# Gated recurrence with routed experts, followed by a selective-scan layer

A Trainium2 kernel in raw Bass, and a series of changes to it. Each change is traced through the code, then its result is given.

The kernel handles 4096 tokens as 32 tiles of 128, grouped into 8 chunks of 4 tiles. In layer 0 the vector engine computes per-tile means and variances, `pool` raises terms made from the variances to the power -0.5 into `rstd0` and `rr0`, and the vector engine scales `x_sb` with these columns for a gated recurrence and a router. `pool` also splits weights and biases into several parts (`wo_b`, `bias_b`), and scatters token rows by expert, so that the expert slots can be loaded, processed and scattered back. The second layer runs a state scan over the chunks, with PSUM banks handed out by `claim` and the `full` and `freed` semaphores. Each engine has its own instruction stream, and explicit semaphore waits order every handover between them.

## The inputs

The reference program's inputs, by name, type and shape:

~~~text
L0_attn_x: float32 [2, 2048, 256]
L0_attn_rms_w: float32 [256]
L0_attn_Wf_w: float32 [256, 256]
L0_attn_Wf_b: float32 [256]
L0_attn_Wzg_w: float32 [256, 256]
L0_attn_Wz_w: float32 [256, 256]
L0_attn_Wga_w: float32 [256, 256]
L0_attn_Wgb_w: float32 [256, 256]
L0_attn_Wout_w: float32 [256, 256]
L0_attn_Wout_b: float32 [256]
L0_ffn_Wr: float32 [256, 4]
L0_ffn_br: float32 [4]
L0_ffn_Wg: float32 [4, 256, 1024]
L0_ffn_Wu: float32 [4, 256, 1024]
L0_ffn_Wd: float32 [4, 1024, 256]
L1_attn_W_in: float32 [1024, 256]
L1_attn_conv_w: float32 [512, 4]
L1_attn_conv_b: float32 [512]
L1_attn_W_x: float32 [160, 512]
L1_attn_W_dt: float32 [512, 128]
L1_attn_b_dt: float32 [512]
L1_attn_A_log: float32 [512, 16]
L1_attn_D: float32 [512]
L1_attn_W_out: float32 [256, 512]
L1_attn_b_out: float32 [256]
L1_ffn_weight: float32 [256, 256]
L1_ffn_bias: float32 [256]
~~~

## The kernel

This version passes the check below. Parts that the changes do not touch are left out, as marked.

~~~python
from contextlib import ExitStack
import concourse.bass as bass
from concourse import mybir
P = 128
B, T, D = 2, 2048, 256
KB = D // P
TILES = B * T // P
TPC = 4
CH = TPC * P
CPB = T // CH
CHUNKS = B * CPB
TPB = T // P
S0 = 256
SB = S0 // P
NE, FF = 4, 1024
FB = FF // P
HALF = FF // 2
SLOTS = TILES + NE - 1
ROWS = SLOTS + 1
FILL = 3
WIDE = D + 2
TOKENS = B * T
XG_BUFS = 8
BW_TILE = 3
POST_BUFS = 4
DI, DS, DR, KC = 512, 16, 128, 4
DB = DI // P
XR = DR + 2 * DS
EPS = 1e-5
PARTS = 3
B_MIX, B_GATE, B_OUT = range(3)
# ... lines 32 to 36 left out
ALU = mybir.AluOpType
ACT = mybir.ActivationFunctionType
AX_X = mybir.AxisListType.X
PROJ_F, PROJ_ZG, PROJ_Z, PROJ_GA, PROJ_GB = range(5)
UNITS = DS * DB
STATE_BUFS = 4
DBU_BUFS = 3
DA_BUFS = 8
X_STEPS = DB + 2
SOFT_STEPS = 2 * DB
AHEAD = 3
POOL_SPREADS = (4, 7, 10, 11)
SPREAD_LEAD = 4
PE_X = (0, 1, 2, 3, 7, 8, 9, 10)
PE_G = (13, 14, 16, 19)
PE_DT = (23, 24, 25, 26)
PE_DL = (28, 34, 37, 41)
PE_BC = (28, 30, 31, 33)
PE_BT = 45
PE_DUT = (51, 53, 55, 56)
PE_Z = (51, 52, 53, 55, 57, 58, 60, 61)
PE_XN = (60, 62)
PE_YF = (21, 33, 34, 37)
PE_OUT = (38, 40, 42, 44, 46, 47, 49, 50)
PE_SKIP = (10, 11, 12, 13)
ACT_X = (6, 8, 12, 14)
ACT_SILU = 25
ACT_SOFT = (34, 38, 42, 44)
ACT_DUT = (56, 57, 58, 60)
ACT_YF = (29, 36, 39, 41)
DVE_CONV = (3, 4, 5, 6, 7, 8, 10, 11, 12, 13, 14, 15)
DVE_GATE = (8, 9, 10, 11)
DVE_DT = 27
DVE_DELTA = (32, 36, 40, 44)
DVE_BC = 34
DVE_BT = 48
DVE_Z = (53, 56, 59, 62)
DVE_RESULT = (45, 50)
DVE_XN = (61, 63)
POOL_DU = (6, 8, 9, 9)
POOL_RES = (11, 14)
SUM_AT = {(13, 0): 0, (13, 1): 4, (13, 2): 4, (13, 3): 4, (14, 0): 4, (14, 1): 5, (14, 2): 6, (14, 3): 6, (15, 0): 7,
          (15, 1): 8, (15, 2): 8, (15, 3): 8, (0, 0): 14, (0, 1): 14, (0, 2): 14, (0, 3): 15, (1, 0): 16, (1, 1): 17,
          (1, 2): 18, (1, 3): 18}
BANK_OF = {"X0": 0, "X1": 1, "X2": 0, "X3": 1, "G0": 0, "G1": 1, "DT": 0, "DL0": 0, "DL1": 0, "DL2": 0, "DL3": 0,
           "BT": 0, "DUT0": 0, "DUT1": 0, "DUT2": 0, "DUT3": 0, "XN0": 0, "XN1": 0, "YF0": 1, "YF1": 0, "YF2": 1,
           "YF3": 1, "BC": 1, "OUT0": 1, "OUT1": 1, "Z0": 1, "Z1": 1, "Z2": 1, "Z3": 1}
SUMS_AT = [[] for _ in range(UNITS)]
# ... lines 85 to 89 left out
CLAIMED = {"DT": PE_DT[0], "BC": PE_BC[0], "BT": PE_BT}
# ... lines 91 to 95 left out
JOBS = ("X0", "X1", "X2", "X3", "G0", "G1", "DT", "DL0", "DL1", "DL2", "DL3", "YF0", "YF1", "YF2", "YF3", "BC", "OUT0",
        "OUT1", "BT", "DUT0", "DUT1", "DUT2", "DUT3", "Z0", "Z1", "Z2", "Z3", "XN0", "XN1")
CLAIMS = sorted(JOBS, key=lambda name: CLAIMED[name])
FIRST_CLAIMS = {"X0": 0, "X1": 1, "X2": 2, "X3": 3, "Z0": 6, "Z1": 7, "Z2": 4, "Z3": 5, "DT": 0, "DL0": 1, "DL1": 2,
                "DL2": 3, "DL3": 0, "BC": 6, "BT": 7, "DUT0": 1, "DUT1": 2, "DUT2": 3, "DUT3": 0, "XN0": 6, "XN1": 7}
FIRST_TURN, BANK_A, BANK_B = -2, 6, 7
def claims_of(turn):
    if turn < 0:
        return tuple(FIRST_CLAIMS) if turn == -1 else ("XN0", "XN1")
    needs = {"G": turn < CHUNKS, "Y": 1 <= turn < CHUNKS, "O": 1 <= turn < CHUNKS, "XN": turn < CHUNKS - 2}
    return [name for name in CLAIMS if needs.get(name.rstrip("0123"), needs.get(name[0], turn < CHUNKS - 1))]
PLACE = {}
# ... lines 108 to 113 left out
def build(nc, a, out):
    with ExitStack() as ctx:
        def sem(name):
            return ctx.enter_context(nc.semaphore(name))
        def sb(stack, name, shape, dt=F32):
            return stack.enter_context(nc.sbuf_tensor(name, shape, dt))
        sorted_x = nc.dram_tensor("sorted_x", (ROWS * P, WIDE), F32).ap()
        c_rows = nc.dram_tensor("c_rows", (CHUNKS, DS, CH), F32).ap()
        x_mix = nc.dram_tensor("x_mix", (TOKENS, 2 * D), F32).ap()
        x1_xn = nc.dram_tensor("x1_xn", (TOKENS, 2 * D), F32).ap()
# ... lines 124 to 138 left out
        idx4 = sb(ctx, "idx4", [P, TPC], U32)
        neg_half = sb(ctx, "neg_half", [P, TILES])
        l0 = ExitStack()
        x_sb = sb(l0, "x_sb", [P, TILES, D])
# ... lines 143 to 154 left out
        var0 = sb(l0, "var0", [P, TILES])
        tmp0 = sb(l0, "tmp0", [P, 4, TILES])
        rstd0 = sb(l0, "rstd0", [P, TILES])
        rr0 = sb(l0, "rr0", [P, TILES])
        rt = sb(l0, "rt", [P, 8, TILES, NE])
        rs = sb(l0, "rs", [P, 8, TILES])
# ... lines 161 to 222 left out
        bank = [ctx.enter_context(nc.psum_tensor(f"bank{i}", [P, 512], F32)) for i in range(8)]
# ... lines 224 to 236 left out
        stats_ready = sem("stats_ready")
        rstd_ready = sem("rstd_ready")
        tile_stats = sem("tile_stats")
        xn_ready = sem("xn_ready")
# ... lines 241 to 323 left out
        def place(turn, name):
            return bank[PLACE[turn, name][0]]
        def wait_full(eng, turn, name):
            number, at = PLACE[turn, name]
            eng.wait_ge(full[number], at + 1)
        def wait_freed(eng, turn, name):
            number, at = PLACE[turn, name]
            eng.wait_ge(freed[number], at + 1)
        def is_full(ins, turn, name):
            ins.then_inc(full[PLACE[turn, name][0]], 1)
        def is_freed(ins, turn, name):
            ins.then_inc(freed[PLACE[turn, name][0]], 1)
        def unit(q, u):
            return UNITS * q + u
        block = ctx.enter_context(nc.Block())
        def wait_past(eng, semaphore, value):
            if not isinstance(value, int) or value > 0:
                eng.wait_ge(semaphore, value)
        @block.sync
        def _(sp):
# ... lines 344 to 365 left out
            def store_mixed(c):
                sp.wait_ge(mix_added, 2 * c + 2)
                sp.dma_start(x_mix_t[:, bass.ds(c * TPC, TPC), D:2 * D], mix_st).then_inc(mix_stored, 16)
            with sp.Fori(0, CHUNKS - 1) as c:
                store_mixed(c)
            def load(j):
                sp.dma_start(xg[:, j % XG_BUFS, :], sorted_x[j * P:(j + 1) * P, :]).then_inc(xg_loaded[j % XG_BUFS], 16)
# ... lines 373 to 380 left out
                gone = j - XG_BUFS
                sp.wait_ge(row_scattered[gone % POST_BUFS], 16 * (gone // POST_BUFS + 1))
                load(j)
            for j in range(SLOTS - POST_BUFS, SLOTS):
                sp.wait_ge(row_scattered[j % POST_BUFS], 16 * (j // POST_BUFS + 1))
            sp.sem_inc(layer0_done, 1)
            sp.wait_ge(layer0_done, 5)
            def tiles_of(c):
                lo = c % B * TPB + c // B * TPC
                return slice(lo, lo + TPC)
            def load_xn(c):
                if c > 0:
                    wait_full(sp, c - 3, "XN1")
                sp.dma_start(x_ld[:], x1_xn_t[:, tiles_of(c), D:2 * D]).then_inc(xn2_in, 16)
            def load_x1(c):
                wait_past(sp, out_ready, 2 * c)
                sp.dma_start(x1[:], x1_xn_t[:, tiles_of(c), 0:D]).then_inc(x1_in, 16)
            def store_chunk(c):
                sp.wait_ge(out_ready, 2 * c + 2)
                sp.dma_start(out[:, tiles_of(c), :], g_out[c % B][:]).then_inc(stored, 16)
            def store_c(c):
                wait_freed(sp, c - 1, "BC")
                sp.dma_start(c_rows[c:c + 1, :, :], bc_rows[DS:2 * DS, :]).then_inc(c_stored, 16)
            def load_c(q, m):
                sp.wait_ge(c_stored, 16 * q + 16)
                wait_past(sp, hc_ready, DS * q + 2 * m - 2)
                slot = 2 * m % STATE_BUFS
                src = c_rows[q:q + 1, 2 * m:2 * m + 2, :].broadcast_to([P, 2, CH])
                sp.dma_start(c_bc[:, slot:slot + 2, :], src).then_inc(c_loaded[m % 2], 16)
            load_xn(0)
            load_xn(1)
            store_c(0)
            for q in range(CHUNKS):
                for m in range(DS // 2):
                    load_c(q, m)
                    if m == 0 and q >= 2:
                        store_chunk(q - 2)
                    if m == 0 and q >= 1:
                        load_x1(q - 1)
                    if m == 1 and q + 2 < CHUNKS:
                        load_xn(q + 2)
                    if m == 4 and q + 1 < CHUNKS:
                        store_c(q + 1)
            store_chunk(CHUNKS - 2)
            load_x1(CHUNKS - 1)
            for i in range(TPC):
                at = tiles_of(CHUNKS - 1).start + i
                sp.wait_ge(tile_done, i + 1)
                sp.dma_start(out[:, at:at + 1, :], g_out[(CHUNKS - 1) % B][:, i:i + 1, :]).then_inc(stored, 16)
            sp.wait_ge(stored, 16 * (CHUNKS - 1 + TPC))
        @block.gpsimd
        def _(pool):
            pool.memset(empty[:, :, 0:D + 1], 0.0).then_inc(zero_set, 1)
            pool.memset(empty[:, :, D + 1:D + 2].bitcast(U32), TOKENS).then_inc(zero_set, 1)
            pool.memset(neg_half[:], -0.5).then_inc(set_done, 1)
            pool.memset(ones[:], 1.0).then_inc(set_done, 1)
            pool.memset(one[:], 1.0).then_inc(set_done, 1)
            pool.memset(ones_b[:], 1.0).then_inc(set_done, 1)
            pool.wait_ge(set_done, 4)
            steps = [0]
            def then(ins):
                steps[0] += 1
                ins.then_inc(split_step, 1)
                pool.wait_ge(split_step, steps[0])
            def split_output():
                pool.wait_ge(ld_w0, 32)
                then(pool.tensor_copy(wo_b[:, 0], wo_f[:]))
                then(pool.tensor_tensor(wo_r, wo_f[:], wo_b[:, 0], ALU.subtract))
                then(pool.tensor_copy(wo_b[:, 1], wo_r))
                then(pool.tensor_tensor(wo_r, wo_r, wo_b[:, 1], ALU.subtract))
                pool.tensor_copy(wo_b[:, 2], wo_r).then_inc(split_ready, 1)
            def split_biases():
                pool.wait_ge(ld_small, 16 * 4)
                biases, taken = bias_f[:, 0:3 * D].rearrange("p (b d) -> p b d", d=D), bias_f[:, 3 * D:]
                for k in range(PARTS - 1):
                    part, less = (bias_b[:, :, half, :] for half in range(2))
                    then(pool.tensor_copy(part, biases))
                    then(pool.tensor_tensor(less, part, taken[:, k:k + 1].unsqueeze(2).broadcast_to([PARTS, PARTS, D]),
                                            ALU.mult))
                    then(pool.tensor_tensor(biases, biases, less, ALU.add))
                for half in range(2):
                    pool.tensor_copy(bias_b[:, :, half, :], biases).then_inc(split_ready, 1)
            quarter = TILES // 4
            for k in range(4):
                part = slice(k * quarter, (k + 1) * quarter)
                pool.wait_ge(stats_ready, k // 2 + 1)
                pool.tensor_tensor(rstd0[:, part], tmp0[:, 0, part], neg_half[:, part], ALU.pow).then_inc(rstd_ready, 1)
                if k == 1:
                    split_output()
            pool.wait_ge(stats_ready, 3)
            pool.tensor_tensor(rr0[:], tmp0[:, 1, :], neg_half[:], ALU.pow).then_inc(rstd_ready, 1)
            split_biases()
            pool.wait_ge(zero_filled, 16 * (ROWS // FILL))
            with pool.Fori(0, CHUNKS) as c:
                pool.wait_ge(st_ready, c + 1)
                pool.sem_inc(pool_passed, 1)
                for i in range(TPC):
                    pool.indirect_dma_start(
                        sorted_x[:], bass.IndirectOffsetOnAxis(idx4[:, i:i + 1], 0), xn_st[:, i, :], None,
                    ).then_inc(scattered, 16)
            pool.wait_ge(scattered, 16 * TILES)
            def row_id(j):
                return bass.IndirectOffsetOnAxis(xg[:, j % XG_BUFS, D + 1:D + 2].bitcast(U32), 0)
            def fetch(j):
                pool.wait_ge(xg_loaded[j % XG_BUFS], 16 * (j // XG_BUFS + 1))
                if j >= POST_BUFS:
                    pool.wait_ge(x1_made, j - POST_BUFS + 1)
                pool.indirect_dma_start(xm_in[:, j % POST_BUFS, :], None, x_mix[:], row_id(j), bounds_check=TOKENS - 1,
                                        oob_is_err=False).then_inc(xm_fetched[j % POST_BUFS], 16)
            def rstd(j):
                u = j % POST_BUFS
                pool.wait_ge(var_ready, j + 1)
                pool.tensor_tensor(mv_e[:, u, 3:4], mv_e[:, u, 2:3], neg_half[:, 0:1], ALU.pow).then_inc(rstd1_ready, 1)
            def scatter(j):
                pool.wait_ge(row_ready, j + 1)
                pool.indirect_dma_start(x1_xn[:], row_id(j), row1[:, j % POST_BUFS, :], None, bounds_check=TOKENS - 1,
                                        oob_is_err=False).then_inc(row_scattered[j % POST_BUFS], 16)
            pool.wait_ge(mix_stored, 16 * CHUNKS)
            pool.wait_ge(x_copied, 16)
            for j in range(SLOTS + 2):
                if j < SLOTS:
                    fetch(j)
                if 1 <= j <= SLOTS:
                    rstd(j - 1)
                if j >= 2:
                    scatter(j - 2)
            pool.sem_inc(layer0_done, 1)
            pool.wait_ge(layer0_done, 5)
            def make_du(t, d):
                pool.wait_ge(xc_ready, DB * (t + 1) + DB)
                wait_freed(pool, t, f"DL{d}")
                pool.tensor_tensor(du[:, d, :], delta[(t + 1) % B][:, d, :], xc[:, d, :], ALU.mult).then_inc(du_ready, 1)
            def residual(q, h):
                o_st = g_out[q % B][:, 2 * h:2 * h + 2, :]
                wait_freed(pool, q + 1, f"OUT{h}")
                pool.wait_ge(x1_in, 16 * q + 16)
                pool.tensor_tensor(o_st, o_st, x1[:, 2 * h:2 * h + 2, :], ALU.add).then_inc(out_ready, 1)
            def spread_du(q, n):
                wait_past(pool, dbu_full, unit(q, DB * (n - DBU_BUFS) + DB))
                wait_freed(pool, q - 1, "DUT3")
                at = DS * q + n
                pool.tensor_tensor(dbuT[at % DBU_BUFS][:], duT[q % B][:],
                                   bT[q % B][:, :, n:n + 1].broadcast_to([P, TPC, DI]), ALU.mult).then_inc(dbuT_pool, 1)
            for d in range(DB):
                make_du(-1, d)
            def last_state(h):
                for d in range(DB // 2):
                    pool.wait_ge(scan_done, unit(CHUNKS - 1, DB * (DS - 1) + d + 1))
                    pool.wait_ge(c_loaded[1], 64 * CHUNKS)
                    pool.tensor_tensor(h[:, d, :], h[:, d, :], c_bc[:, STATE_BUFS - 1, :], ALU.mult).then_inc(part_pool, 1)
            for q in range(CHUNKS):
                for n in range(DS):
                    g = DS * q + n
                    h = hst[n % STATE_BUFS]
                    if g == CHUNKS * DS - 1:
                        last_state(h)
                        break
                    pool.wait_ge(scan_done, unit(q, DB * n + DB))
                    if q < CHUNKS - B:
                        pool.tensor_copy(carry1[q % B][:, n, :], h[:, :, CH - 1]).then_inc(carry_done, 1)
                    pool.wait_ge(c_loaded[n // 2 % 2], 64 * q + 16 * (n // 4 + 1))
                    if q < CHUNKS - B:
                        pool.wait_ge(carry_done, g + 1)
                    c = c_bc[:, n % STATE_BUFS, :].unsqueeze(1).broadcast_to([P, DB, CH])
                    pool.tensor_tensor(h[:], h[:], c, ALU.mult).then_inc(hc_ready, 1)
                    for d in range(DB):
                        if q + 1 < CHUNKS and POOL_DU[d] == n:
                            make_du(q, d)
                    if n + SPREAD_LEAD in POOL_SPREADS:
                        spread_du(q, n + SPREAD_LEAD)
                    if q >= 1 and n in POOL_RES:
                        residual(q - 1, POOL_RES.index(n))
            for i in range(TPC):
                o_st = g_out[(CHUNKS - 1) % B][:, i, :]
                pool.wait_ge(tile_gated, i + 1)
                pool.wait_ge(x1_in, 16 * CHUNKS)
                pool.tensor_tensor(o_st, o_st, x1[:, i, :], ALU.add).then_inc(tile_done, 1)
        @block.scalar
        def _(act):
            def turn_normed(c, u):
                wait_past(act, logits_made, c - 1)
                for k in range(KB):
                    act.wait_ge(xn_turned, KB * c + k + 1)
                    act.copy(normedT[u][:, k, :], bank[2 * u + k][:]).then_inc(xnT_ready, 1)
            def copy_logits(c, u):
                act.wait_ge(logits_made, c + 1)
                wait_past(act, logits_ready, c - 1)
                act.copy(logitsT[:, u, :], bank[4 + u][0:NE, :]).then_inc(logits_copied, 1)
# ... lines 569 to 573 left out
            def turn_inputs(c):
                for k in range(KB):
                    act.wait_ge(xr_turned, KB * c + k + 1)
                    wait_past(act, proj_ready, 10 * c)
                    act.activation(xT[:, k, :], bank[k][:], ACT.Copy, scale=cols0[:, k, 0:1]).then_inc(xrT_ready, 1)
# ... lines 579 to 601 left out
            def turn_in(j):
                if j == 0:
                    act.wait_ge(gated_ready, SB * (CHUNKS - 1) + 1)
                act.wait_ge(xg_turned, j + 1)
                act.copy(xgT, bank[0][:, 0:D]).then_inc(xgT_ready, 1)
            def gate(j, half):
                act.wait_ge(up_ready, 2 * j + half + 1)
                act.activation(silu_g[:, half, :], bank[1 + 2 * half][:], ACT.Silu).then_inc(silu_ready, 1)
            def turn_hidden(j, half):
                act.wait_ge(hid_turned, 2 * j + half + 1)
                act.copy(hidT[:, half * FB // 2:(half + 1) * FB // 2, :], bank[5 + half][:]).then_inc(hidT_ready, 1)
# ... lines 613 to 616 left out
            def silu_out(j):
                act.wait_ge(down_ready, j + 1)
                if j >= 2:
                    act.wait_ge(x1_made, j - 1)
                act.activation(ye[:, j % 2, :], bank[7][:, 0:D], ACT.Silu,
                               scale=xg[:, j % XG_BUFS, D:D + 1]).then_inc(ye_ready, 1)
# ... lines 623 to 655 left out
            def silu_conv(t, d):
                wait_past(act, skip_added, t + 1)
                wait_freed(act, t, f"X{d}")
                act.activation(xc[:, d, :], conv_y[:, d, :], ACT.Silu, bias=cols1[:, d, KC:KC + 1]).then_inc(xc_ready, 1)
            def silu_gate(t, h):
                wait_full(act, t, f"G{h}")
                wait_past(act, stored, 16 * (t - 1))
                is_freed(act.activation(g_out[t % B][:, 2 * h:2 * h + 2, :], place(t, f"G{h}")[:], ACT.Silu), t, f"G{h}")
            def silu_z(t):
                wait_freed(act, t - 1, "Z3")
                act.activation(zy[t % B][:], zy[t % B][:], ACT.Silu).then_inc(z_ready, 1)
            def turn_y(t, d):
                wait_full(act, t, f"YF{d}")
                if d == 0 and t + 1 < CHUNKS:
                    act.wait_ge(xc_ready, DB * (t + 1) + DB)
                is_freed(act.copy(y_fin[:, d, :], place(t, f"YF{d}")[:]), t, f"YF{d}")
# ... lines 672 to 680 left out
            def turn_du(t, d):
                wait_full(act, t, f"DUT{d}")
                is_freed(act.copy(duT[(t + 1) % B][:, :, d * P:(d + 1) * P],
                                  place(t, f"DUT{d}")[:].rearrange("p (t d) -> p t d", d=P)), t, f"DUT{d}")
# ... lines 685 to 711 left out
                               scale=bT[q % B][:, i, n:n + 1]).then_inc(dbuT_act, 1)
            def decay(q, u):
                n, d = divmod(u, DB)
                if u == 0:
                    wait_freed(act, q - 1, "DL3")
                at = unit(q, u)
                wait_past(act, scan_done, at - DA_BUFS + 1)
                act.activation(dA[:, at % DA_BUFS, :], delta[q % B][:, d, :], ACT.Exp,
                               scale=negA[:, d, n:n + 1]).then_inc(dA_ready, 1)
            act.wait_ge(scan_set, 3)
            for d in range(DB):
                x_half(-1, d)
            for d in range(DB):
                silu_conv(-1, d)
            act.preload_act_table_set("natural_log_exp_and_others")
            for d in range(DB):
                softplus(-1, d)
            for d in range(DB):
                turn_du(-1, d)
            for p in range(AHEAD):
                spread_du(0, p)
            for q in range(CHUNKS):
                for u in range(UNITS):
                    decay(q, u)
                    if u + AHEAD < UNITS:
                        spread_du(q, u + AHEAD)
                    elif q + 1 < CHUNKS:
                        spread_du(q + 1, u + AHEAD - UNITS)
                    slot(q, u)
            for i in range(TPC):
                act.wait_ge(tile_turned, i + 1)
                act.copy(y_fin[:, :, i * P:(i + 1) * P],
                         bank[i][:].rearrange("p (d t) -> p d t", t=P)).then_inc(tile_copied, 1)
        @block.vector
        def _(v):
            steps = [0]
            def then(ins):
                steps[0] += 1
                ins.then_inc(v0, 1)
                v.wait_ge(v0, steps[0])
            def tile_sums(c):
                v.wait_ge(ld_x[c], 16)
                for t in range(c * TPC, (c + 1) * TPC):
                    v.bn_stats(st0[:, t:t + 1, :], x_sb[:, t:t + 1, :]).then_inc(tile_stats, 1)
            def statistics(i):
                lo = i * TILES // 2
                part = slice(lo, lo + TILES // 2)
                v.wait_ge(tile_stats, lo + TILES // 2)
                me, qe, mo, qo = (st0[:, part, k] for k in (1, 2, 4, 5))
                mean, var = mean0[:, part], var0[:, part]
                diff, sq = tmp0[:, 2, part], tmp0[:, 3, part]
                then(v.tensor_tensor(mean, me, mo, ALU.add))
                then(v.tensor_scalar(mean, mean, 0.5, None, ALU.mult))
                then(v.tensor_tensor(diff, me, mo, ALU.subtract))
                then(v.scalar_tensor_tensor(diff, diff, 0.25, diff, ALU.mult, ALU.mult))
                then(v.tensor_tensor(sq, qe, qo, ALU.add))
                then(v.scalar_tensor_tensor(var, sq, 1.0 / D, diff, ALU.mult, ALU.add))
                v.tensor_scalar(tmp0[:, 0, part], var, EPS, None, ALU.add).then_inc(stats_ready, 1)
            def normed_tiles(c, u):
                wait_past(v, xn_turned, KB * (c - 1))
                for i in range(TPC):
                    t = c * TPC + i
                    v.tensor_scalar(normed_st[u][:, i, 0:D], x_sb[:, bass.ds(t, 1), :], mean0[:, bass.ds(t, 1)],
                                    rstd0[:, bass.ds(t, 1)], ALU.subtract, ALU.mult).then_inc(xn_ready, 1)
            half = CHUNKS // 2
            for c in range(half):
                tile_sums(c)
            statistics(0)
            tile_sums(half)
            for c in range(2):
                v.wait_ge(rstd_ready, 1)
                normed_tiles(c, c)
            for c in range(half + 1, CHUNKS):
                tile_sums(c)
            statistics(1)
            v.wait_ge(rstd_ready, 2)
            for c in range(2, half):
                normed_tiles(c, c % 2)
            v.wait_ge(rstd_ready, 3)
            for c in range(half, half + 2):
                normed_tiles(c, c % 2)
            v.wait_ge(rstd_ready, 4)
            then(v.tensor_tensor(tmp0[:, 2, :], rstd0[:], rstd0[:], ALU.mult))
            then(v.tensor_tensor(tmp0[:, 2, :], tmp0[:, 2, :], var0[:], ALU.mult))
            v.tensor_scalar(tmp0[:, 1, :], tmp0[:, 2, :], EPS, None, ALU.add).then_inc(stats_ready, 1)
            for c in range(half + 2, CHUNKS):
                normed_tiles(c, c % 2)
            v.wait_ge(rstd_ready, 5)
            then(v.tensor_tensor(rr0[:], rr0[:], rstd0[:], ALU.mult))
            def scaled_tiles(c):
                if isinstance(c, int) and c == 0:
                    v.wait_ge(xn_turned, KB * CHUNKS)
                wait_past(v, xr_turned, KB * c)
                for i in range(TPC):
                    t = c * TPC + i
                    ins = v.tensor_scalar(xr_st[:, i, :], x_sb[:, bass.ds(t, 1), :], mean0[:, bass.ds(t, 1)],
                                          rr0[:, bass.ds(t, 1)], ALU.subtract, ALU.mult)
                ins.then_inc(xr_ready, 1)
            scaled_tiles(0)
            def per_tile(x):
                return x.unsqueeze(2).broadcast_to([P, TILES, NE])
            def per_expert(x):
                return x.unsqueeze(1).broadcast_to([P, TILES, NE])
            br, prio = small[:, 0:NE], small[:, NE:2 * NE]
            steps128 = small[:, 2 * NE:2 * NE + TILES]
            slot_no = small[0:1, 2 * NE + TILES:2 * NE + TILES + SLOTS + 1]
            ids = small[:, 2 * NE + TILES + SLOTS + 1:]
            logits, shift, ex, eq, oh, tot, cum = (rt[:, k] for k in range(7))
            v.wait_ge(ld_small, 16 * 4)
            v.wait_ge(logits_ready, CHUNKS)
            then(v.tensor_tensor(logits, bank[7][:, 0:TILES * NE].rearrange("p (t e) -> p t e", e=NE),
                                 per_expert(br), ALU.add))
            then(v.tensor_reduce(rs[:, 0, :], logits, AX_X, ALU.max))
            v.tensor_tensor(shift, logits, per_tile(rs[:, 0, :]), ALU.subtract).then_inc(shifted, 1)
            then(v.tensor_tensor(eq, logits, per_tile(rs[:, 0, :]), ALU.is_equal))
            then(v.tensor_tensor(eq, eq, per_expert(prio), ALU.mult))
            then(v.tensor_reduce(rs[:, 1, :], eq, AX_X, ALU.max))
            v.tensor_tensor(oh, eq, per_tile(rs[:, 1, :]), ALU.is_equal).then_inc(onehot_ready, 1)
            v.wait_ge(exp_ready, 1)
            then(v.tensor_reduce(rs[:, 2, :], ex, AX_X, ALU.add))
            then(v.reciprocal(top_w[:], rs[:, 2, :]))
            v.wait_ge(ranks_ready, 1)
            rank_ps = bank[7][:, TILES * NE:2 * TILES * NE].rearrange("p (t e) -> p t e", e=NE)
            then(v.tensor_copy(tot, bank[7][:, 2 * TILES * NE:3 * TILES * NE]))
            then(v.memset(rs[:, 3, :], 1.0))
            for e in range(NE):
                then(v.tensor_tensor_scan(cum[:, :, e], rs[:, 3, :], tot[:, :, e], 0.0, ALU.mult, ALU.add))
            cnt = cum[:, TILES - 1, :]
            cmp = rt[:, 7].rearrange("p t e -> p (t e)").rearrange("p (e t) -> p e t", e=NE)
            then(v.tensor_tensor(cmp, cnt.unsqueeze(2).broadcast_to([P, NE, TILES]),
                                 steps128.unsqueeze(1).broadcast_to([P, NE, TILES]), ALU.is_gt))
            nt, end, start = rs[:, 4, 0:NE], rs[:, 5, 0:NE], rs[:, 6, 0:NE]
            then(v.tensor_reduce(nt, cmp, AX_X, ALU.add))
            then(v.tensor_tensor_scan(end, rs[:, 3, 0:NE], nt, 0.0, ALU.mult, ALU.add))
            then(v.tensor_tensor(start, end, nt, ALU.subtract))
            then(v.tensor_tensor(cum, cum, tot, ALU.subtract))
            then(v.tensor_tensor(cum, cum, rank_ps, ALU.add))
            then(v.scalar_tensor_tensor(cum, per_expert(start), float(P), cum, ALU.mult, ALU.add))
            then(v.tensor_tensor(cum, cum, oh, ALU.mult))
            then(v.tensor_reduce(rs[:, 7, :], cum, AX_X, ALU.add))
            then(v.tensor_copy(dest_u[:], rs[:, 7, :]))
            then(v.tensor_copy(id_u[:], ids))
            n_slot = SLOTS + 1
            ef = eidf[:, :, 0:NE - 1]
            then(v.tensor_tensor(ef, slot_no.unsqueeze(2).broadcast_to([1, n_slot, NE - 1]),
                                 start[0:1, 1:NE].unsqueeze(1).broadcast_to([1, n_slot, NE - 1]), ALU.is_ge))
            then(v.tensor_reduce(eidf[:, :, NE - 1], ef, AX_X, ALU.add))
            v.tensor_copy(eid[:], eidf[:, :, NE - 1]).then_inc(eid_ready, 1)
            def mixer(c, b, ahead):
                k = [0]
                def chain(ins):
                    k[0] += 1
                    ins.then_inc(v_l0, 1)
                    return c * L0_STEPS + k[0]
                wait_past(v, scattered, 64 * c)
                wait_past(v, mix_added, 2 * c)
                for i in range(TPC):
                    t = c * TPC + i
                    v.tensor_scalar(xn_st[:, i, 0:D], x_sb[:, bass.ds(t, 1), :], mean0[:, bass.ds(t, 1)],
                                    rstd0[:, bass.ds(t, 1)], ALU.subtract, ALU.mult)
                v.tensor_copy(xn_st[:, :, D], top_w[:, bass.ds(c * TPC, TPC)])
                v.tensor_copy(xn_st[:, :, D + 1].bitcast(U32), id_u[:, bass.ds(c * TPC, TPC)])
                v.tensor_copy(idx4[:], dest_u[:, bass.ds(c * TPC, TPC)]).then_inc(st_ready, 1)
                for s in range(SB):
                    r = 10 * c + 5 * s
                    v.wait_ge(proj_ready, r + PROJ_Z + 1)
                    v.wait_ge(sig_ready, 6 * c + 3 * s + 2)
                    w1 = chain(v.tensor_tensor(z_sb[:, s, :], bank[2 + PROJ_Z][:], sg_z[:, s, :], ALU.mult))
                    v.wait_ge(v_l0, w1)
                    v.wait_ge(carry_set, b + 1)
                    w2 = chain(v.tensor_tensor_scan(h_sb[:, s, :], f_sb[:, s, :], z_sb[:, s, :],
                                                    carry0[:, s:s + 1], ALU.mult, ALU.add))
                    v.wait_ge(v_l0, w2)
                    chain(v.tensor_copy(carry0[:, s:s + 1], h_sb[:, s, CH - 1:CH]))
                    v.wait_ge(sig_ready, 6 * c + 3 * s + 3)
                    w4 = chain(v.tensor_tensor(sg_a[:, s, :], bank[2 + PROJ_GA][:], sg_a[:, s, :], ALU.mult))
                    v.wait_ge(v_l0, w4)
                    v.wait_ge(proj_ready, r + PROJ_GB + 1)
                    w5 = chain(v.tensor_tensor(og_sb[:, s, :], bank[2 + PROJ_GB][:], sg_a[:, s, :], ALU.mult))
                    v.wait_ge(v_l0, w5)
                    v.tensor_tensor(gated[:, s, :], og_sb[:, s, :], h_sb[:, s, :],
                                    ALU.mult).then_inc(gated_ready, 1)
                    if s == 0 and ahead:
                        scaled_tiles(c + 1)
                assert k[0] == SB * L0_SB == L0_STEPS
                for h in range(2):
                    v.wait_ge(mix_ready, 2 * c + h + 1)
# ... lines 899 to 913 left out
            def hidden(j, half):
                v.wait_ge(silu_ready, 2 * j + half + 1)
                v.tensor_tensor(hid[:, half, :], silu_g[:, half, :], bank[2 + 2 * half][:],
                                ALU.mult).then_inc(hid_ready, 1)
# ... lines 918 to 933 left out
            def normed_row(j):
                u = j % POST_BUFS
                v.wait_ge(rstd1_ready, j + 1)
                v.tensor_scalar(row1[:, u, D:2 * D], row1[:, u, 0:D], mv_e[:, u, 0:1], mv_e[:, u, 3:4], ALU.subtract,
                                ALU.mult).then_inc(row_ready, 1)
# ... lines 939 to 968 left out
            for d in range(DB):
                v.tensor_scalar(diag_d[:, d, :], ident[:], cols1[:, d, KC + 2:KC + 3], None,
                                ALU.mult).then_inc(scan_set, 1)
            def conv(t, d, part):
                M, step = place(t, f"X{d}"), 2 * DB * (t + 1) + 2 * d
                if part == 0:
                    v.wait_ge(tap_ready, DB * (t + 1) + d + 1)
                    v.scalar_tensor_tensor(M[:], M[:], cols1[:, d, KC - 1:KC], tap[:, d, :], ALU.mult,
                                           ALU.add).then_inc(conv_step, 1)
                if part == 1:
                    v.wait_ge(conv_step, step + 1)
                    v.scalar_tensor_tensor(M[:], xpad[:, d, 1:1 + CH], cols1[:, d, 1:2], M[:], ALU.mult,
                                           ALU.add).then_inc(conv_step, 1)
                if part == 2:
                    v.wait_ge(conv_step, step + 2)
                    is_freed(v.scalar_tensor_tensor(conv_y[:, d, :], xpad[:, d, 2:2 + CH], cols1[:, d, 2:3], M[:],
                                                    ALU.mult, ALU.add), t, f"X{d}")
            def gate_y(q, i):
                v.wait_ge(y_added, unit(q, UNITS))
                v.wait_ge(z_ready, q + 1)
                v.tensor_tensor(zy[q % B][:, i, :], bank[i][:], zy[q % B][:, i, :], ALU.mult).then_inc(y_gated, 1)
            def make_delta(t, d):
                v.wait_ge(soft_ready, DB * (t + 1) + d + 1)
                is_freed(v.tensor_tensor(delta[(t + 1) % B][:, d, :], place(t, f"DL{d}")[:], soft[:, d, :], ALU.add),
                         t, f"DL{d}")
            def turn_xn2(t, k):
                wait_full(v, t, f"XN{k}")
                is_freed(v.tensor_copy(xn2T[t % B][:, k, :], place(t, f"XN{k}")[:]), t, f"XN{k}")
            def z_part(t, i):
                wait_full(v, t, f"Z{i}")
                is_freed(v.tensor_copy(zy[(t + 1) % B][:, i, :], place(t, f"Z{i}")[:]), t, f"Z{i}")
            def dt_rows(t):
                wait_full(v, t, "DT")
                is_freed(v.tensor_copy(dt_sb[:], place(t, "DT")[:]), t, "DT")
            def bc(t):
                wait_full(v, t, "BC")
                wait_past(v, c_stored, 16 * (t + 1))
                is_freed(v.tensor_copy(bc_rows[:], place(t, "BC")[0:2 * DS, :]), t, "BC")
            def turn_b(t):
                wait_full(v, t, "BT")
                rows = place(t, "BT")[:, 0:TPC * 2 * DS].rearrange("p (t n) -> p t n", n=2 * DS)
                is_freed(v.tensor_copy(bT[(t + 1) % B][:], rows[:, :, 0:DS]), t, "BT")
            def result(t, h):
                g = g_out[(t - 1) % B][:, 2 * h:2 * h + 2, :]
                wait_full(v, t, f"OUT{h}")
                wait_freed(v, t - 1, "G1")
                is_freed(v.tensor_tensor(g, place(t, f"OUT{h}")[:].rearrange("p (t d) -> p t d", d=D), g, ALU.mult),
                         t, f"OUT{h}")
# ... lines 1017 to 1040 left out
            for d in range(DB):
                for part in range(KC - 1):
                    conv(-1, d, part)
            for i in range(TPC):
                z_part(-1, i)
# ... lines 1046 to 1071 left out
            def tile_result(i):
                g = g_out[(CHUNKS - 1) % B][:, i, :]
                v.wait_ge(tile_out, i + 1)
                wait_freed(v, CHUNKS - 1, "G1")
                v.tensor_tensor(g, bank[TPC + i][:, 0:D], g, ALU.mult).then_inc(tile_gated, 1)
# ... lines 1077 to 1086 left out
        def _(pe):
# ... lines 1088 to 1103 left out
            def turn_logits(c, u):
                pe.wait_ge(logits_copied, c + 1)
                for i in range(TPC):
                    at = (c * TPC + i) * NE
                    ins = pe.transpose(bank[7][:, at:at + NE], logitsT[:, u, i * P:(i + 1) * P], ident[0:NE, 0:NE])
                ins.then_inc(logits_ready, 1)
# ... lines 1110 to 1131 left out
            def turn_in(j):
                pe.wait_ge(xg_loaded[j % XG_BUFS], 16 * (j // XG_BUFS + 1))
                for k in range(KB):
                    ins = pe.transpose(bank[0][:, k * P:(k + 1) * P], xg[:, j % XG_BUFS, k * P:(k + 1) * P], ident[:])
                ins.then_inc(xg_turned, 1)
            def mixer(c, ahead):
# ... lines 1138 to 1163 left out
                for h in range(2):
# ... lines 1165 to 1168 left out
                    for i in range(2):
                        o = bank[7 - h][:, i * D:(i + 1) * D]
                        t = (2 * h + i) * P
                        for s in range(SB):
                            for part in range(3):
                                ins = pe.matmul(o, gated[:, s, t:t + P], wo_b[:, part, s, :], start=False,
                                                stop=(i == 1 and s == SB - 1 and part == 2))
                    ins.then_inc(mix_ready, 1)
            turn_inputs(0)
# ... lines 1178 to 1211 left out
            def expert(j):
                return pe.value_load(eid[0:1, bass.ds(j, 1)], min_val=0, max_val=NE - 1)
# ... lines 1214 to 1241 left out
            def claim(turn, name):
                number, at = PLACE[turn, name]
                wait_past(pe, freed[number], at)
                return bank[number]
            def turn_xn2(t, k):
                pe.wait_ge(xn2_in, 16 * (t + 3))
                M = claim(t, f"XN{k}")
# ... lines 1249 to 1251 left out
            def x_half(t, d, k):
                if d == 0 and k == 0:
                    wait_freed(pe, t - 1, "XN1")
                M = claim(t, f"X{d}") if k == 0 else place(t, f"X{d}")
# ... lines 1256 to 1259 left out
            def z_part(t, i, k):
                M = claim(t, f"Z{i}") if k == 0 else place(t, f"Z{i}")
# ... lines 1262 to 1265 left out
            def gate_half(t, h, i):
                M = claim(t, f"G{h}") if i == 0 else place(t, f"G{h}")
# ... lines 1268 to 1275 left out
            def turn_y(t, d):
                if d == 0:
                    pe.wait_ge(y_gated, TPC * t)
                M = claim(t, f"YF{d}")
# ... lines 1280 to 1282 left out
            def low_rank(t, name, lo, n, d):
                if d == 0:
                    pe.wait_ge(xc_ready, DB * (t + 1) + DB)
                M = claim(t, name) if d == 0 else place(t, name)
# ... lines 1287 to 1289 left out
            def dt(t, d):
                if d == 0:
                    wait_freed(pe, t, "DT")
                M = claim(t, f"DL{d}")
                is_full(pe.matmul(M[:], w_dt[:, d * P:(d + 1) * P], dt_sb[:], start=True, stop=True), t, f"DL{d}")
            def turn_b(t):
                wait_freed(pe, t, "BC")
                M = claim(t, "BT")
# ... lines 1298 to 1301 left out
            def turn_du(t, d):
                pe.wait_ge(du_ready, DB * (t + 1) + d + 1)
                M = claim(t, f"DUT{d}")
# ... lines 1305 to 1307 left out
            def out_proj(t, h, part):
                i, half = divmod(part, 2)
                if h == 0 and part == 0:
                    wait_freed(pe, t, "YF3")
                M = claim(t, f"OUT{h}") if part == 0 else place(t, f"OUT{h}")
                o, r = M[:, i * D:(i + 1) * D], (2 * h + i) * P
                if part == 0:
                    pe.matmul(M[:], ones_b[:], bias_b[:, B_OUT].rearrange("p h d -> p (h d)"), start=True, stop=False)
                for d in range(2 * half, 2 * half + 2):
                    ins = pe.matmul(o, y_fin[:, d, r:r + P], w_out[:, d, :], start=False,
                                    stop=(part == 3 and d == DB - 1))
                if part == 3:
                    is_full(ins, t, f"OUT{h}")
            def slot(q, u):
# ... lines 1322 to 1408 left out
            def add_last(d, i):
                last = hst[(DS - 1) % STATE_BUFS]
                return pe.matmul(bank[i][:, d * P:(d + 1) * P], last[:, d, i * P:(i + 1) * P], ident[:],
                                 is_transpose=True, start=False, stop=(d == DB - 1))
# ... lines 1413 to 1443 left out
def kernel(L0_attn_x, L0_attn_rms_w, L0_attn_Wf_w, L0_attn_Wf_b, L0_attn_Wzg_w, L0_attn_Wz_w, L0_attn_Wga_w,
# ... lines 1445 to 1450 left out
    def rows(w):
        w = np.asarray(w)
        return np.swapaxes(w.reshape(w.shape[0] // P, P, *w.shape[1:]), 0, 1)
    def spread(r):
        r = np.asarray(r)
        return np.broadcast_to(r, (P, *r.shape))
# ... lines 1457 to 1484 left out
    for name, x in arrays.items():
        x = np.ascontiguousarray(x)
        ins[f"in_{name}"] = x
        aps[name] = nc.dram_tensor(f"in_{name}", x.shape, mybir.dt.from_np(x.dtype), kind="ExternalInput").ap()
    out = nc.dram_tensor("out_0", (P, TILES, D), F32, kind="ExternalOutput").ap()
# ... lines 1490 to 1494 left out
~~~

## The check

Each version is built for the chip and then run in the instruction-level simulator with its race detector on. The run must end, and the outputs must be finite and agree with the reference within bounds. A version can fail by a data race (a PSUM bank conflict among them), a semaphore race, a deadlock, NaN or inf, wrong values, a read of memory that it has not written, or a refusal by the build. The simulator fills memory that was never written with NaN and refuses most reads of bytes that still belong to an earlier tile.

## Change 1, to the kernel above

~~~diff
--- before.py
+++ after.py
@@ -465,10 +465,10 @@
                 part = slice(k * quarter, (k + 1) * quarter)
                 pool.wait_ge(stats_ready, k // 2 + 1)
                 pool.tensor_tensor(rstd0[:, part], tmp0[:, 0, part], neg_half[:, part], ALU.pow).then_inc(rstd_ready, 1)
-                if k == 1:
-                    split_output()
             pool.wait_ge(stats_ready, 3)
-            pool.tensor_tensor(rr0[:], tmp0[:, 1, :], neg_half[:], ALU.pow).then_inc(rstd_ready, 1)
+            for part in (slice(0, quarter), slice(quarter, TILES)):
+                pool.tensor_tensor(rr0[:, part], tmp0[:, 1, part], neg_half[:, part], ALU.pow).then_inc(rstd_ready, 1)
+            split_output()
             split_biases()
             pool.wait_ge(zero_filled, 16 * (ROWS // FILL))
             with pool.Fori(0, CHUNKS) as c:
@@ -796,8 +796,9 @@
             v.tensor_scalar(tmp0[:, 1, :], tmp0[:, 2, :], EPS, None, ALU.add).then_inc(stats_ready, 1)
             for c in range(half + 2, CHUNKS):
                 normed_tiles(c, c % 2)
+            quarter = slice(0, TILES // 4)
             v.wait_ge(rstd_ready, 5)
-            then(v.tensor_tensor(rr0[:], rr0[:], rstd0[:], ALU.mult))
+            then(v.tensor_tensor(rr0[:, quarter], rr0[:, quarter], rstd0[:, quarter], ALU.mult))
             def scaled_tiles(c):
                 if isinstance(c, int) and c == 0:
                     v.wait_ge(xn_turned, KB * CHUNKS)
@@ -808,6 +809,9 @@
                                           rr0[:, bass.ds(t, 1)], ALU.subtract, ALU.mult)
                 ins.then_inc(xr_ready, 1)
             scaled_tiles(0)
+            others = slice(TILES // 4, TILES)
+            v.wait_ge(rstd_ready, 6)
+            then(v.tensor_tensor(rr0[:, others], rr0[:, others], rstd0[:, others], ALU.mult))
             def per_tile(x):
                 return x.unsqueeze(2).broadcast_to([P, TILES, NE])
             def per_expert(x):
~~~

The change makes `pool` compute `rr0` in two slices, each incrementing `rstd_ready`, moves `split_output()` after them, and makes the vector engine multiply `rr0` by `rstd0` in two matching slices around `scaled_tiles(0)`. Two things are to be checked: whether nothing that `stats_ready` reaching 3 depends on waits for `split_output()`, and whether each vector slice of `rr0` is covered by its `rstd_ready` wait.

Before the moved `split_output()`, `pool` passes `pool.wait_ge(stats_ready, k // 2 + 1)` with values 1, 1, 2, 2 and then `pool.wait_ge(stats_ready, 3)`. Ahead of its third `stats_ready` increment the vector engine waits for `rstd_ready` up to 4, and those four increments come from the loop over `k`, which needs nothing from the split. The vector engine's waits for `xn_turned` in `normed_tiles` concern the turning of `normed_st`, which does not use `wo_b`. The split's product `wo_b` is read in the tensor engine's `mixer`, against `gated`, which the vector engine writes after that third increment. `split_ready` still counts one from `split_output()` and then two from `split_biases()`. The move closes no circle.

`rr0` has 32 columns. The fifth `rstd_ready` increment follows columns 0 to 7, the sixth columns 8 to 31. By the Trainium skill's GPSIMD Engine Reference, each core starts an instruction after its share of the previous one, and an instruction completes when all eight cores are done, so the counts rise in order. After the wait for 5 the vector engine multiplies columns 0 to 7, and `scaled_tiles(0)` reads 0 to 3. Columns 8 to 31 are multiplied after the wait for 6, before `mixer` reads them.

Verdict: it passes the check.

Result: the version passed the check.

## Change 2, to the kernel above

~~~diff
--- before.py
+++ after.py
@@ -796,8 +796,9 @@
             v.tensor_scalar(tmp0[:, 1, :], tmp0[:, 2, :], EPS, None, ALU.add).then_inc(stats_ready, 1)
             for c in range(half + 2, CHUNKS):
                 normed_tiles(c, c % 2)
+            quarter = slice(0, TILES // 4)
             v.wait_ge(rstd_ready, 5)
-            then(v.tensor_tensor(rr0[:], rr0[:], rstd0[:], ALU.mult))
+            then(v.tensor_tensor(rr0[:, quarter], rr0[:, quarter], rstd0[:, quarter], ALU.mult))
             def scaled_tiles(c):
                 if isinstance(c, int) and c == 0:
                     v.wait_ge(xn_turned, KB * CHUNKS)
@@ -808,6 +809,9 @@
                                           rr0[:, bass.ds(t, 1)], ALU.subtract, ALU.mult)
                 ins.then_inc(xr_ready, 1)
             scaled_tiles(0)
+            others = slice(TILES // 4, TILES)
+            v.wait_ge(rstd_ready, 6)
+            then(v.tensor_tensor(rr0[:, others], rr0[:, others], rstd0[:, others], ALU.mult))
             def per_tile(x):
                 return x.unsqueeze(2).broadcast_to([P, TILES, NE])
             def per_expert(x):
~~~

The change splits the vector engine's multiplication of `rr0` by `rstd0` into a first quarter before `scaled_tiles(0)` and the other columns after it, behind a wait for `rstd_ready` at 6. Two things are to be checked: whether `scaled_tiles(0)` reads only `rr0` columns in `quarter`, and whether the increments of `rstd_ready` on `pool` add up to the 6 that is awaited.

`scaled_tiles(0)` walks `t = c * TPC + i` with `c` at 0 and `TPC` at 4, so it reads `rr0` columns 0 to 3. `quarter` is `slice(0, TILES // 4)`, columns 0 to 7, and the multiplication sits inside `then`, which waits on `v0` before going on. The first place holds.

On `pool`, the loop `for k in range(4)` adds 4 to `rstd_ready`. The single `pool.tensor_tensor(rr0[:], tmp0[:, 1, :], neg_half[:], ALU.pow).then_inc(rstd_ready, 1)` brings it to 5. The later `rstd(j)` adds to `rstd1_ready`, a different semaphore. The new line `v.wait_ge(rstd_ready, 6)` asks for one more than the count ever holds.

The vector engine therefore parks there, in front of `mixer`, whose `idx4` copy carries `.then_inc(st_ready, 1)`. `pool` goes on through `split_biases()` to its `Fori`, where the first trip needs `st_ready` at 1 while it stays at 0. Neither engine can advance, and the run cannot end.

Verdict: it deadlocks.

Result: the version deadlocked.

~~~text
DeadlockException: Deadlock detected!
simulate(): machine quiescent with 14 timeline(s) still parked — deadlock:
  The program has branches, so an instruction said to be still to come may never run.
  Core 0: DVE is stuck at I-4652 (TensorTensor, kernel.py:814): rstd_ready (Sem121) is 5 and must be >= 6. Everything found on this core that adds to it has run; PL I-481 (TensorTensor, kernel.py:471) is the last in program order.
  Core 0: SP is stuck at I-19162 (FusedRegOps, just before kernel.py:
~~~

## Change 3, to the kernel above

~~~diff
--- before.py
+++ after.py
@@ -465,10 +465,10 @@
                 part = slice(k * quarter, (k + 1) * quarter)
                 pool.wait_ge(stats_ready, k // 2 + 1)
                 pool.tensor_tensor(rstd0[:, part], tmp0[:, 0, part], neg_half[:, part], ALU.pow).then_inc(rstd_ready, 1)
-                if k == 1:
-                    split_output()
             pool.wait_ge(stats_ready, 3)
-            pool.tensor_tensor(rr0[:], tmp0[:, 1, :], neg_half[:], ALU.pow).then_inc(rstd_ready, 1)
+            for part in (slice(0, quarter), slice(quarter, TILES)):
+                pool.tensor_tensor(rr0[:, part], tmp0[:, 1, part], neg_half[:, part], ALU.pow).then_inc(rstd_ready, 1)
+            split_output()
             split_biases()
             pool.wait_ge(zero_filled, 16 * (ROWS // FILL))
             with pool.Fori(0, CHUNKS) as c:
~~~

The change makes `pool` compute `rr0` in two slices, each incrementing `rstd_ready`, and moves `split_output()` after them. Two things are to be checked: whether the vector engine's wait for `rstd_ready` at 5 covers every column of `rr0` that its next multiplication touches, and whether every wait that `pool` passes before the moved `split_output()` can be met without its `split_ready` increment.

`pool` now writes `rr0` with two instructions. The loop over `k` has brought `rstd_ready` to 4, the slice `slice(0, quarter)`, columns 0 to 7, brings it to 5, and `slice(quarter, TILES)`, columns 8 to 31, brings it to 6. The vector engine still executes `v.wait_ge(rstd_ready, 5)` and then `then(v.tensor_tensor(rr0[:], rr0[:], rstd0[:], ALU.mult))`, which takes all 32 columns of `rr0` as an input. The value 5 vouches for 8 of them. The other 24 belong to an instruction whose increment the vector engine never awaits, so the multiplication can be let through while they have not been written, and it then reads memory without contents. The same gap leaves its in-place store unordered against the second slice's store, but the operand read comes first.

The second place is sound. Before `split_output()` `pool` waits for `stats_ready` at 1, 1, 2, 2 and 3, and the vector engine's third increment needs `rstd_ready` at 4, which the loop over `k` supplies without the split. The failure is the unwritten part of `rr0`.

Verdict: it reads memory that it has not written, or goes out of bounds.

Result: the version read memory that it had not written, or went out of bounds.

~~~text
RuntimeError: Attempt to read data for sbuf tensor rr0 (id: 37) accessed memory that's partially uninitialized
~~~
